# A change to a kernel

A Trainium2 kernel in raw Bass. Each change is traced through the code before it is run; then its result is given, and at the end why.

## The inputs

From the reference program:

~~~python
kernel_name = 'mk_vit_tower_cls_d1_tok_img768_r4_59e121'
~~~

The reference program's inputs, by name, type and shape:

~~~text
x: float32 [4, 3, 512, 192]
cls_tok: float32 [1, 1, 192]
L0_tok_freq_bands: float32 [6]
L0_tok_W: float32 [192, 6912]
L0_attn_norm1_w: float32 [192]
L0_attn_norm2_w: float32 [192]
L0_attn_wq: float32 [192, 512]
L0_attn_wk: float32 [192, 512]
L0_attn_wv: float32 [192, 192]
L0_attn_wo: float32 [192, 192]
L0_attn_bo: float32 [192]
L0_attn_u_param: float32 [8, 64]
L0_attn_v_param: float32 [8, 64]
L0_attn_w_pos: float32 [8, 64, 32]
L0_attn_w1: float32 [192, 384]
L0_attn_b1: float32 [384]
L0_attn_w2: float32 [384, 192]
L0_attn_b2: float32 [192]
L0_ffn_W1_w: float32 [192, 576]
L0_ffn_W1_b: float32 [576]
L0_ffn_W2_w: float32 [192, 192]
L0_ffn_W2_b: float32 [192]
L0_ffn_r_w: float32 [192, 8]
L0_ffn_r_b: float32 [8]
L0_ffn_fc_w: float32 [8, 192, 768]
L0_ffn_fc_b: float32 [8, 768]
L0_ffn_proj_w: float32 [8, 768, 192]
L0_ffn_proj_b: float32 [8, 192]
L0_ffn_ln1_w: float32 [192]
L0_ffn_ln1_b: float32 [192]
L0_ffn_ln2_w: float32 [192]
L0_ffn_ln2_b: float32 [192]
~~~

## The kernel

This version passes the check below. Parts that the changes do not touch are left out, as marked.

~~~python
from contextlib import ExitStack
import math
import numpy as np
import concourse.bass as bass
from concourse import mybir
ALU = mybir.AluOpType
ACT = mybir.ActivationFunctionType
AX = mybir.AxisListType
F32 = mybir.dt.float32
F32R = mybir.dt.float32r
BF16 = mybir.dt.bfloat16
U32 = mybir.dt.uint32
I32 = mybir.dt.int32
B = 4
N = 512
L = N + 1
D = 192
DC = D // 2
BANDS = 6
XK = 3 * D
PADL = L + 1
HALF = PADL // 2
PADX = PADL + 2
WINS = 2 * B
TOK = B * PADL
TILE = 112
TILES = [(t * TILE, min(TILE, L - t * TILE)) for t in range(5)]
NT = len(TILES)
WROWS = 112
H1, DK1, DV1, NPOS = 8, 64, 24, 32
REACH = 256
CHUNK, CHUNKS = 171, 3
POSW = (CHUNK - 1) * (CHUNKS - 1) + CHUNK
H2, DH2 = 12, 16
G4 = 4
VW = 32
FF1 = 2 * D
EXPERTS, TOPK, HID = 8, 2, 4 * D
HC = HID // 128
NO_SIGN = 0x7FFFFFFF
TWO_PI = 6.283185307179586
EPS = 1e-5
BIG = 1e30
GROUPS = [(c0, 2, f) for c0 in (0, 2) for f in range(BANDS)] + [(4, 1, j) for j in range(BANDS // 2)]
UNITS = [(c0 + i, f) for c0, n, f in GROUPS for i in range(n)]
NE = len(GROUPS)
NU = len(UNITS)
BLOCKS = ((0, 128), (128, 64))
class Shared:
# ... lines 50 to 55 stand in the diff
    x_in, w_in = [sem(f"x_in{c}") for c in range(5)], [sem(f"w_in{g}") for g in range(NE)]
    raw_in = [sem(f"raw_in{g}") for g in range(NE)]
    freq_in, ident_in, cls_in, zeroed = sem("freq_in"), sem("ident_in"), sem("cls_in"), sem("zeroed")
    consts_set, edges_set = sem("consts_set"), sem("edges_set")
    rounded, turn_done, aturn_done = sem("rounded"), sem("turn_done"), sem("aturn_done")
    sin_done, cos_done, feat_free, passed = sem("sin_done"), sem("cos_done"), sem("feat_free"), sem("turns_passed")
    w_hi, w_lo, hi_done, lo_done = sem("w_hi"), sem("w_lo"), sem("hi_done"), sem("feat_lo")
    pairs = [g for g in range(NE) if GROUPS[g][1] == 2]
    NPAIR = len(pairs)
    sums_done, tokens_done, stated, aggregated = sem("sums_done"), sem("tokens_done"), sem("stated"), sem("aggregated")
    rooted, inverted, y_ready, h1_ready = sem("rooted"), sem("inverted"), sem("y_ready"), sem("h1_ready")
    h1_flipped, h1_out, kept = sem("h1_flipped"), sem("h1_out"), sem("kept")
    cls_stated, cls_rooted, cls_rows, cls_flipped, cls_cols_set, cls_set = (
        sem("cls_stated"), sem("cls_rooted"), sem("cls_rows"), sem("cls_flipped"), sem("cls_cols_set"), sem("cls_set"))
    attn_in, merge_in, merged, merged_out = sem("attn_in"), sem("merge_in"), sem("merged"), sem("merged_out")
    rows_in, base_set = sem("rows_in"), sem("base_set")
    h1_hi, x_first_in, attn_raw_in, attn_hi, attn_lo, merged_hi = (
        sem("h1_hi"), sem("x_first_in"), sem("attn_raw_in"), sem("attn_hi"), sem("attn_lo"), sem("merged_hi"))
    last_group = [max(g for g, (c0, n, _) in enumerate(GROUPS) if c0 <= c < c0 + n) for c in range(5)]
    first_unit = [sum(n for _, n, _ in GROUPS[:g]) for g in range(NE)]
    with ExitStack() as ctx:
        sb = lambda n, sh, dt=F32: ctx.enter_context(nc.sbuf_tensor(n, sh, dt))
        sb("place_rest", [128, 12 * 2 * D - 3 * PADX])
        place = s.place
        raw = place[:, :].rearrange("p (g j n) -> p g j n", g=NPAIR, j=2)
        raw_q, raw_k = (place[:, 2 * H1 * DK1 * i:2 * H1 * DK1 * (i + 1)].rearrange("p (c n) -> p c n", c=2) for i in range(2))
        raw_v = place[:, 4 * H1 * DK1:4 * H1 * DK1 + 2 * H1 * DV1].rearrange("p (c n) -> p c n", c=2)
        x = sb("x", [128, 5, N])
        w = sb("w", [128, 2 * NE, D])
        h1x, h1_stored = s.h1x, s.h1_stored
        feat = sb("feat", [128, NF, 2, 2, N])
        w_parts = sb("w_parts", [128, NPAIR, 2, 2, D], F32R)
        parts = sb("parts", [128, NF, 2, 2, N], F32R)
        near = sb("near", [128, NF, 2, N], I32)
        turn = sb("turn", [128, NF, 2, N])
# ... lines 91 to 112 left out
        def _(sp):
# ... lines 114 to 116 left out
            for g in range(NE):
# ... lines 118 to 124 left out
                if g == 1:
                    sp.dma_start(s.ident[:, :], s.d["ident"]).then_inc(ident_in, 16)
# ... lines 127 to 172 left out
        def _(pool):
# ... lines 174 to 184 left out
        def _(dve):
            dve.memset(half_pi[:, :], TWO_PI / 4).then_inc(consts_set, 1)
            dve.memset(eps[:, 0:1], EPS).then_inc(consts_set, 1)
            dve.memset(eps[:, 1:2], EPS * EPS).then_inc(consts_set, 1)
# ... lines 189 to 292 left out
            def cls_norm():
# ... lines 294 to 296 left out
                for k, row in enumerate((s.y_cls[:, :], cls_row[:, 1, :])):
# ... lines 298 to 347 left out
        def _(act):
# ... lines 349 to 371 left out
            def take_h1(i):
                act.wait_ge(h1_stored, i * 16 + 16)
                for c, (_, rows) in enumerate(BLOCKS):
# ... lines 375 to 380 left out
            act.wait_ge(consts_set, 3)
# ... lines 382 to 411 left out
        def _(pe):
# ... lines 413 to 455 left out
            def turn_over(i, src, out, ready, flipped, free, freed):
                pe.wait_ge(free, freed)
                for c, (c0, rows) in enumerate(BLOCKS):
                    for m in range(4):
                        if c == 0:
                            pe.wait_ge(ready, i * 4 + m + 1)
                        mm = pe.transpose(out[c][0:rows, 128 * m:128 * m + 128], src[:, m, c0:c0 + rows], s.ident[:, :])
# ... lines 463 to 466 left out
                for g in range(NE - NF, NE):
                    pe.wait_ge(sin_done, b * NE + g + 1)
                    pe.wait_ge(cos_done, b * NE + g + 1)
                for m in range(4):
                    for g in range(NE - NF, NE):
                        for j in range(2):
                            mm = pe.matmul(sums[m][:, 0:D], feat[:, g % NF, j, 0, 128 * m:128 * m + 128], w[:, 2 * g + j, :],
                                           start=False, stop=g == NE - 1 and j == 1)
                    mm.then_inc(sums_done, 1)
            def image(b, first, last=False):
                for g in range(NE - NF if last else NE):
                    group(b, g, first)
                    if not first and g == 6:
                        turn_h1(b - 1)
                    if first and g == 10:
                        pe.wait_ge(ident_in, 16)
                        pe.wait_ge(cls_rows, 2)
                        for c, (c0, rows) in enumerate(BLOCKS):
                            mm = pe.transpose(cls_flip[0:rows, c:c + 1], cls_row[:, 1, c0:c0 + rows], s.ident[0:1, 0:1])
                        mm.then_inc(cls_flipped, 1)
            image(0, True)
            pe.wait_ge(cls_cols_set, 2)
            with pe.Fori(1, B - 1) as b:
                image(b, False)
            image(B - 1, False, last=True)
            last_groups(B - 1)
            pe.wait_ge(merge_in, 48)
            pe.wait_ge(tokens_done, 4 * B)
            for c in range(2):
                for h in range(H1):
                    pe.matmul(s.bank[c][:, NPOS * h:NPOS * h + NPOS], wqT[:, h, c, :], wpos[:, h, :], start=True, stop=True)
            for h in range(H1):
                r = NPOS * (h % G4)
                mm = pe.matmul(s.bank[2][r:r + NPOS, h // G4:h // G4 + 1], wpos[:, h, :], vT[:, h:h + 1], start=True, stop=True,
# ... lines 501 to 506 stand in the diff
    LAG = 4
    LATE = 3
    RT, MR, TT = 4, 5, LATE + 1
    SLOTS = G4 + 1
    FIRST_SUM = G4 * NT + LATE
    SUMMING = {FIRST_SUM: (0, 1), FIRST_SUM + 1: (2, 3), FIRST_SUM + 2: (4,), FIRST_SUM + 3: (5, 6), FIRST_SUM + 4: (7, 8, 9)}
    SUMMED = {NT: 0, 2 * NT: 1}
    score_pair = lambda g: g % 2
    slot = lambda h: h if h < SLOTS else h - SLOTS
    by_vector = lambda g: g in (4, 6, 8) or g > AHEAD + 2 and g % 2 == 1
    vector_parts = lambda n: sum(by_vector(g) for g in range(n))
    scalar_parts = lambda n: n - vector_parts(n)
    RING = s.RING
    sem = lambda n: s.sem(f"a_{n}")
    (table_set, image_in, made, hi_done, prod_free, repeated_h, repeated_l, part1, rest1, part2, part3, stacked) = (
        sem("table_set"), sem("image_in"), sem("made"), sem("hi_done"),
        sem("prod_free"), sem("repeated_h"), sem("repeated_l"), sem("part1"), sem("rest1"), sem("part2"), sem("part3"),
        [sem(f"stacked{i}") for i in range(2)])
    (pos_done, pos_out_a, pos_out_d, scores_done, biased, exp_done, flipped, put_a, put_d) = (
        sem("pos_done"), sem("pos_out_a"), sem("pos_out_d"), sem("scores_done"), sem("biased"), sem("exp_done"),
        sem("flipped"), sem("put_a"), sem("put_d"))
    passed, cls_kept = sem("passed"), sem("cls_kept")
    stored, bias_in = [sem(f"stored{i}") for i in range(RING)], [sem(f"bias_in{i}") for i in range(MR)]
    (total_inv, weighed, values_done, values_out, wo_done, image_done, pad_set) = (
        sem("total_inv"), sem("weighed"), sem("values_done"), sem("values_out"), sem("wo_done"), sem("image_done"),
        sem("pad_set"))
    PRODS = [("p", 0), ("p", 1), ("q", 0), ("k", 0), ("v", (0, 1)), ("v", (2, 3)), ("v", (4,))] + [
        (k, p) for p in range(1, H1 // 2) for k in "qk"]
    EARLY = 4
    EARLY_TILES = {NG - 10: 0, NG - 7: 1, NG - 4: 2}
    LAST_EARLY = EARLY - 1
    early_pair = lambda n, first: (3, 1, 0, 2)[n] if first else 2
    late_pair = lambda n: (3, 1, 0, 3, 1, 0, 1, 2, 3)[n - EARLY]
    last_late = lambda n, pair: max([m for m in range(EARLY, n) if late_pair(m) == pair], default=None)
    BEHIND = ((5, 0), (5, 1), (6, 0), (7, 0), (7, 1), (8, 0), (8, 1), (9, 0), (9, 1), (10, 0))
    after_product = lambda n, w: [g for g, place in enumerate(BEHIND) if place == (n, w)]
    NP = len(PRODS)
    first_parts = lambda n: sum({"v": 0, "p": 1}.get(kind, 2) for kind, _ in PRODS[:n])
    NHI = first_parts(NP)
    with ExitStack() as ctx:
# ... lines 547 to 573 left out
        def _(sp):
# ... lines 575 to 620 left out
        def _(pool):
# ... lines 622 to 649 left out
        def _(pe):
            def product(i, n, pair, between=lambda w: None, windows=(0, 1)):
                kind, p = PRODS[n]
                wt = {"p": wqpos, "q": wq, "k": wk, "v": wv}[kind]
                for w in windows:
                    out = pairs[pair][w]
                    if kind != "v" or w < len(p):
                        for t, (weight, c, part) in enumerate(((0, 0, 0), (0, 0, 1), (1, 0, 0), (0, 1, 2), (1, 1, 2))):
# ... lines 658 to 666 left out
            def image(b, more):
# ... lines 668 to 675 left out
                def position(g):
                    h, t = divmod(g, NT)
                    i0, r = TILES[t]
                    if g == 0:
                        pe.wait_ge(prod_free, b * NP + EARLY)
                    else:
                        wait_position_out(g)
                    if g == AHEAD:
                        pe.wait_ge(prod_free, b * NP + last_late(NP, 2) + 1)
# ... lines 685 to 690 left out
                def score(g):
                    h, t = divmod(g, NT)
                    i0, r = TILES[t]
                    if g < 2:
                        pe.wait_ge(prod_free, b * NP + last_late(NP, score_pair(g)) + 1)
# ... lines 696 to 705 left out
                def flip(g):
                    i0, r = TILES[g % NT]
                    pe.wait_ge(weighed, b * NG + g + 1)
                    if g == 0:
                        pe.wait_ge(prod_free, (b + 1) * NP)
                    for jb in range(NT):
                        if g >= 1 and jb in (0, 3):
                            pe.wait_ge(put_d if jb else put_a, b * NG + g)
                        mm = pe.transpose(pairs[3][jb // 3][0:TILE, TILE * (jb % 3):TILE * (jb % 3) + r],
                                          scores[0:r, g % TT, TILE * jb:TILE * jb + TILE], s.ident[0:r, 0:r])
                    mm.then_inc(flipped, 1)
                def values(hg, w, jb, tiles):
# ... lines 718 to 726 left out
                    for k in range(G4):
                        h = hg * G4 + k
                        mm = pe.matmul(out[VW * k:VW * k + VW, 0:HALF], v[0:rows, jb, VW * h:VW * h + VW],
                                       probsT[0:rows, slot(h), jb, w * HALF:w * HALF + HALF],
                                       start=jb == 0, stop=jb == NT - 1, skip_group_check=True)
# ... lines 732 to 740 left out
                def late_product(n):
                    if n == EARLY:
                        pe.wait_ge(prod_free, EARLY)
# ... lines 744 to 747 left out
                    else:
                        pe.wait_ge(prod_free, b * NP + last_late(n, late_pair(n)) + 1)
# ... lines 750 to 753 left out
                def early_product(n, w):
                    if w == 0 and n:
                        pe.wait_ge(prod_free, b * NP + NP + n)
                    elif w == 0:
                        pe.wait_ge(image_in, b * 16 + 16)
                        wait_position_out(NG)
                    elif n == 0:
                        pe.wait_ge(values_out, b * 4 + 2)
                    product(b + 1, n, early_pair(n, False), windows=(w,))
                for n in range(EARLY, NP):
                    late_product(n)
                for g in range(NG):
                    score(g)
                    if g >= LATE:
                        flip(g - LATE)
                    if g + AHEAD < NG:
                        position(g + AHEAD)
                    for n in SUMMING.get(g, ()):
                        values(0, n // NT, n % NT, G4 * NT)
                    for w in range(2):
                        if more and g - w in EARLY_TILES:
                            early_product(EARLY_TILES[g - w], w)
                if more:
                    early_product(LAST_EARLY, 0)
                flip(NG - 3)
                if more:
                    early_product(LAST_EARLY, 1)
                flip(NG - 2)
                for jb in range(NT):
                    values(1, 0, jb, NG - 2)
                flip(NG - 1)
                project(0)
                for jb in range(NT):
                    values(1, 1, jb, NG)
                project(1)
# ... lines 789 to 797 stand in the diff
            def take(i, n, pair, heads=(0, 1)):
                kind, p = PRODS[n]
                whole = psum2(pair)
                if kind == "v":
                    return
                act.wait_ge(made, i * NP + n + 1)
                if kind == "p":
                    if not isinstance(i, int):
                        act.wait_ge(stacked[p], 16 * 3 * G4 * i)
                    act.activation(halves(parts[:, p, 0, :]), whole, ACT.Identity, bias=s.v_cols[:, p:p + 1]).then_inc(hi_done, 1)
                    return
                for e in heads:
                    h = 2 * p + e
                    dst, src = (q if kind == "q" else kh)[0:DK1, h, 0:PADL], whole[DK1 * e:DK1 * e + DK1]
                    if kind == "q":
                        act.activation(halves(dst), src, ACT.Identity, bias=s.u_cols[DK1 * e:DK1 * e + DK1, h:h + 1]).then_inc(hi_done, 1)
                    else:
                        act.copy(halves(dst), src).then_inc(hi_done, 1)
            def repeat(i, n):
                kind, p = PRODS[n]
                if kind == "k":
                    for e in range(2):
                        h = 2 * p + e
                        act.wait_ge(hi_done, i * NHI + first_parts(n) + e + 1)
                        act.copy(kh[DK1:128, h, 0:PADL], kh[0:DK1, h, 0:PADL].bitcast(F32)).then_inc(repeated_h, 1)
            def second_part(i, p):
                act.wait_ge(rest1, i * 2 + p + 1)
                act.copy(parts[:, p, 1, :], rest[:, :]).then_inc(part2, 1)
            def image(b, more):
                def position_out(g):
                    act.wait_ge(pos_done, b * NG + g + 1)
                    if g >= RT:
                        x = (g - RT) % RING
                        act.wait_ge(stored[x], 16 * (b * (NG // RING) + (g - RT) // RING + 1))
                    act.copy(*position_row(g)).then_inc(pos_out_a, 1)
# ... lines 833 to 896 left out
            act.activation(s.idle[:, :], s.ident[:, 0:1], ACT.Sqrt)
        @block.vector
        def _(dve):
            dve.tensor_copy(table[:, :], s.raw_table).then_inc(table_set, 1)
            dve.wait_ge(pad_set, 7)
            def take(i, n, pair):
# ... lines 903 to 905 left out
                if kind == "v":
                    for w, t in enumerate(p):
# ... lines 908 to 910 left out
                    out.then_inc(prod_free, 1)
                elif kind == "p":
# ... lines 913 to 920 left out
                    dve.sem_inc(prod_free, 1)
                else:
# ... lines 923 to 935 left out
                    if kind == "q":
                        out.then_inc(prod_free, 1)
                        return
                    dve.wait_ge(s.lo_done, i * H1 + 2 * p + 2)
                    dve.sem_inc(prod_free, 1)
# ... lines 941 to 1021 left out
class GlobalNorm:
    def __init__(self, nc, s, ctx, tag, weight, bias):
        sem = lambda n: s.sem(f"{tag}_{n}")
        sb = lambda n, sh: ctx.enter_context(nc.sbuf_tensor(f"{tag}_{n}", sh, F32))
# ... lines 1026 to 1035 left out
    def tensor(self, pe):
        for c, (_, n) in enumerate(BLOCKS):
# ... lines 1038 to 1040 left out
        for c, (_, n) in enumerate(BLOCKS):
# ... lines 1042 to 1068 left out
def tail_phase(nc, s):
    sem = lambda n: s.sem(f"t_{n}")
    norm2_in, rows_in, chan_in, late_in, h_in = sem("norm2_in"), sem("rows_in"), sem("chan_in"), sem("late_in"), [sem(f"h_in{b}") for b in range(B)]
    consts_set, based, cls_based = sem("consts_set"), sem("based"), sem("cls_based")
# ... lines 1073 to 1084 left out
    c_made, c_out, c_squared, c_rooted, c_inverted, c_scaled, c_flipped1, c_x_hi, c_x_lo = (
        sem("c_made"), sem("c_out"), sem("c_squared"), sem("c_rooted"), sem("c_inverted"), sem("c_scaled"), sem("c_flipped1"),
        sem("c_x_hi"), sem("c_x_lo"))
    c_up_done, c_gelu_done, c_hidden_hi, c_hidden_lo, c_down_done, c_added, c_stated, c_rooted4, c_inverted4, c_z_ready, c_flipped2, c_z_out = (
        sem("c_up_done"), sem("c_gelu_done"), sem("c_hidden_hi"), sem("c_hidden_lo"), sem("c_down_done"), sem("c_added"),
        sem("c_stated"), sem("c_rooted4"), sem("c_inverted4"), sem("c_z_ready"), sem("c_flipped2"), sem("c_z_out"))
    stated, aggregated = sem("stated"), sem("aggregated")
    MC, DA = FF1 // 128, D + 1
    TERMS = ((0, 0), (0, 1), (1, 0))
    SCALE = -1.0 / float(np.sqrt(np.float32(L)))
    block_rows = lambda k: slice(DC * k, DC * k + DC + k)
    with ExitStack() as ctx:
        sb = lambda n, sh, dt=F32: ctx.enter_context(nc.sbuf_tensor(f"t_{n}", sh, dt))
        w1, w2 = s.m_w1[0:DC + 1], s.m_w2
        w1_parts, w2_parts = sb("w1_parts", [DC + 1, 2, 2, FF1], F32R), sb("w2_parts", [128, 2, MC, D], F32R)
# ... lines 1100 to 1103 left out
        whole, hidden = sb("whole", [128, 2, MC, N // 2]), sb("hidden", [128, 2, 2, MC, N // 2], F32R)
# ... lines 1105 to 1118 left out
        c_x = sb("c_x", [DC + 1, 2, 2, B], F32R)
        c_whole, c_hidden = sb("c_whole", [128, MC, B]), sb("c_hidden", [128, 2, MC, B], F32R)
# ... lines 1121 to 1124 left out
        UP, DOWN, CHAIN, P0, P1 = (0, 1), 2, 3, (4, 5), (6, 7)
        CHAINS = (3, 2, 0, 1)
        flip_pair = lambda b, c: P0 if b >= 2 and c else P1
        bank = s.bank
        block = ctx.enter_context(nc.Block(no_gpsimd_drain=True))
        @block.sync
        def _(sp):
# ... lines 1132 to 1151 left out
        def _(pool):
            consts = ((eps[:, :], EPS), (ones_row[:, :], 1.0), (x[DC:DC + 1, :, 0].bitcast(F32), 1.0), (x[DC:DC + 1, :, 1].bitcast(F32), 0.0),
                      (c_x[DC:DC + 1, 0].bitcast(F32), 1.0), (c_x[DC:DC + 1, 1].bitcast(F32), 0.0),
# ... lines 1155 to 1157 left out
            for n, (ap, value) in enumerate(consts):
                if n == 6:
                    pool.wait_ge(c_out, 1)
                    pool.wait_ge(rows_in, 32)
                    pool.tensor_tensor(s.h_cls[:, :], s.h_cls[:, :], c_y[:, :], ALU.add).then_inc(cls_based, 1)
                    pool.wait_ge(cls_based, 1)
                    pool.tensor_tensor(s.h_cls[:, :], s.h_cls[:, :], b2_rows[0:B, :], ALU.add).then_inc(cls_based, 1)
                    pool.wait_ge(cls_based, 2)
                pool.memset(ap, value).then_inc(consts_set, 1)
                pool.wait_ge(consts_set, n + 1)
        @block.tensor
        def _(pe):
            def cls_project():
                for hg in range(2):
                    pe.matmul(bank[DOWN][0:B, 0:D], s.on_cls[:, hg, :], s.wo[:, hg, :], start=hg == 0, stop=False)
                pe.wait_ge(consts_set, 2)
                pe.matmul(bank[DOWN][0:B, 0:D], ones_row[:, :], s.y_cls[:, :], start=False, stop=True).then_inc(c_made, 1)
            def flip1(b):
                for c in range(2):
                    for m in range(4):
                        if c == 0:
                            pe.wait_ge(scaled, b * 4 + m + 1)
                        mm = pe.transpose(bank[P0[c]][0:DC, 128 * m:128 * m + 128], yn[:, m, DC * c:DC * c + DC], s.ident[:, :])
                    mm.then_inc(flipped1, 1)
            def cls_flip1():
                pe.wait_ge(c_scaled, 1)
                for c in range(2):
                    mm = pe.transpose(bank[CHAIN][0:DC, B * c:B * c + B], c_yn[:, DC * c:DC * c + DC], s.ident[0:B, 0:B])
                mm.then_inc(c_flipped1, 1)
            def up(b, w):
                n = 2 * b + w
                pe.wait_ge(x_lo, b * 2 + 2)
                for m in range(MC):
                    if n * MC + m >= 2:
                        pe.wait_ge(gelu_done, n * MC + m - 1)
                    for t, (pw, px) in enumerate(TERMS):
                        for c in range(2):
# ... lines 1195 to 1213 stand in the diff
                                           start=m == t == 0, stop=m == MC - 1 and t == 2)
                mm.then_inc(down_done, 1)
            def cls_down():
                pe.wait_ge(c_hidden_lo, 1)
                for m in range(MC):
                    for t, (ph, pw) in enumerate(TERMS):
                        mm = pe.matmul(bank[CHAIN][0:B, 0:D], c_hidden[:, ph, m, :], w2_parts[:, pw, m, :], start=m == t == 0,
                                       stop=m == MC - 1 and t == 2)
                mm.then_inc(c_down_done, 1)
            def cls_flip2():
                pe.wait_ge(c_z_ready, 1)
                for c, (c0, n) in enumerate(BLOCKS):
                    mm = pe.transpose(bank[CHAIN][0:n, B * c:B * c + B], c_z[:, c0:c0 + n], s.ident[0:B, 0:B])
                mm.then_inc(c_flipped2, 1)
            def gram_of(b):
                pe.wait_ge(z_ready, b * 4 + 4)
                for k in range(2):
                    out = bank[CHAINS[b]][0:DC + k, DA * k:DA * k + DA]
                    for m in range(4):
                        pe.matmul(out, z_tok[:, b, m, block_rows(k)], z_tok[:, b, m, :], start=m == 0, stop=False)
                    mm = pe.matmul(out, c_mask[:, b, block_rows(k)], c_z[:, :], start=False, stop=True)
                mm.then_inc(gram_done, 1)
            def flip2(b):
                pe.wait_ge(z_ready, b * 4 + 4)
                for c, (c0, n) in enumerate(BLOCKS):
                    for m in range(4):
                        mm = pe.transpose(bank[P1[c]][0:n, 128 * m:128 * m + 128], z_tok[:, b, m, c0:c0 + n], s.ident[:, :])
                    mm.then_inc(flipped2, 1)
            def keys_of(b):
                pe.wait_ge(gram_out, b + 1)
                for i in range(2):
                    for k in range(2):
                        mm = pe.matmul(bank[CHAINS[b]][0:DC + i, D * i:D * i + D], gram[0:DC + k, b % 2, k, block_rows(i)], cw1[0:DC + k, k, D:2 * D],
                                       start=k == 0, stop=k == 1)
# ... lines 1248 to 1255 left out
            def turn(b):
                for c in range(2):
                    pe.wait_ge(weighed, b * 2 + c + 1)
                    mm = pe.transpose(bank[CHAINS[b]][0:DC, DC * c:DC * c + DC], weights[:, b % 2, c, :], s.ident[0:DC, 0:DC])
# ... lines 1260 to 1266 left out
                                  start=True, stop=True)
                for c in range(2):
                    mm = pe.matmul(out[0:DC, 2 * D + c:2 * D + c + 1], weightsT[:, b % 2, c, :], cwvT[:, c, 256:257], start=True, stop=True)
                mm.then_inc(mixed, 1)
            def mixed_values(b, c):
                pe.wait_ge(mixed_out, b + 1)
                pe.wait_ge(z_out_a, b + 1)
                pe.wait_ge(z_out_d, b + 1)
                if b or c:
                    pe.wait_ge(o_out, 2 * b + c)
                for w in range(2):
                    for k in range(2):
                        mm = pe.matmul(bank[P0[w]][0:DC, 0:HALF], mix[:, b % 2, k, c, :], zT[:, k, b, HALF * w:HALF * w + HALF],
                                       start=k == 0, stop=k == 1)
                mm.then_inc(o_done, 1)
            def flip3(b, c):
                pe.wait_ge(loaded[b], 32)
                pair = flip_pair(b, c)
                if b < 2 and c:
                    pe.wait_ge(flipped_out_a, b + 1)
                elif b in (1, 2) and not c:
                    pe.wait_ge(flipped_out_d, b)
                elif b == 2:
                    pe.wait_ge(o_out, 2 * B)
                elif b == 3:
                    pe.wait_ge((flipped_out_a, flipped_out_d)[c], b)
                for m in range(4):
                    pe.transpose(bank[pair[m // 2]][0:DC, 128 * (m % 2):128 * (m % 2) + 128], rows[:, b, m, DC * c:DC * c + DC], s.ident[:, :])
                pe.transpose(bank[pair[1]][0:DC, 256:257], last_row[:, b, DC * c:DC * c + DC], s.ident[0:1, 0:1]).then_inc(flipped3, 1)
            def result(b, c, pair):
                pe.wait_ge(flipped_out_a, b + 1)
                pe.wait_ge(flipped_out_d, b + 1)
                for w in range(2):
                    for k in range(2):
                        mm = pe.matmul(bank[pair[w]][:, 0:HALF], cw2[:, k, 128 * c:128 * c + 128], o[:, b % 2, k, w * HALF:w * HALF + HALF],
# ... lines 1302 to 1318 stand in the diff
            pe.wait_ge(c_gelu_done, 1)
            cls_down()
            pe.wait_ge(x_lo, 4)
            flip1(2)
            up(1, 1)
            pe.wait_ge(added_h, 2)
            down(1, 0)
            up(2, 0)
            pe.wait_ge(added_h, 3)
            down(1, 1)
            pe.wait_ge(x_lo, 6)
            flip1(3)
            up(2, 1)
            pe.wait_ge(added_h, 4)
            down(2, 0)
            up(3, 0)
            pe.wait_ge(added_h, 5)
            down(2, 1)
            up(3, 1)
            pe.wait_ge(added_h, 6)
            down(3, 0)
# ... lines 1340 to 1347 stand in the diff
            pe.wait_ge(z_out_a, 1)
            pe.wait_ge(z_out_d, 1)
            flip2(1)
            keys_of(0)
            pe.wait_ge(added_h, 2 * B)
            gram_of(1)
            gates_of(0)
            pe.wait_ge(z_out_a, 2)
            pe.wait_ge(z_out_d, 2)
            flip2(2)
            keys_of(1)
            pe.wait_ge(gelu_done, 2 * B * MC)
            gram_of(2)
            turn(0)
            gates_of(1)
            mix_of(0)
            keys_of(2)
            pe.wait_ge(x_lo, 2 * B)
            mixed_values(0, 0)
            pe.wait_ge(z_out_a, 3)
            pe.wait_ge(z_out_d, 3)
            flip2(3)
            turn(1)
            mixed_values(0, 1)
            mix_of(1)
            gram_of(3)
            mixed_values(1, 0)
            gates_of(2)
            keys_of(3)
            mixed_values(1, 1)
            turn(2)
            pe.wait_ge(z_out_a, 4)
            pe.wait_ge(z_out_d, 4)
            flip3(0, 0)
            mix_of(2)
            flip3(0, 1)
            mixed_values(2, 0)
            gates_of(3)
            pe.wait_ge(consts_set, 11)
            result(0, 0, (2, 3))
            mixed_values(2, 1)
            turn(3)
            pe.wait_ge(added, 1)
            result(0, 1, (2, 3))
            mix_of(3)
            flip3(1, 0)
            mixed_values(3, 0)
            flip3(1, 1)
            mixed_values(3, 1)
            pe.wait_ge(added, 2)
            result(1, 0, (2, 3))
            pe.wait_ge(mixed_out, 4)
            result(1, 1, (0, 1))
            flip3(2, 0)
            flip3(2, 1)
            flip3(3, 0)
            flip3(3, 1)
            pe.wait_ge(added, 3)
            result(2, 0, (2, 3))
            pe.wait_ge(added, 4)
            result(2, 1, (0, 1))
            pe.wait_ge(added, 5)
            result(3, 0, (2, 3))
            pe.wait_ge(added, 6)
            result(3, 1, (0, 1))
        @block.scalar
        def _(act):
            def square(b, into):
                for m in range(4):
                    act.activation(into[:, m, 0:D], s.y[:, b, m, :], ACT.Square, accum_out=ssq[:, b, m:m + 1]).then_inc(squared_a, 1)
            def take_roots(b0, b1):
                act.activation(root[:, b0:b1, :], ssq[:, b0:b1, :], ACT.Sqrt, bias=eps[:, :], scale=1.0 / D).then_inc(rooted, 1)
            def split_x(b):
                for c in range(2):
                    act.wait_ge(flipped1, b * 2 + c + 1)
                    if b >= 2:
                        act.wait_ge(up_done, (b - 1) * 2 * MC)
                    act.activation(x[0:DC, b % 2, 0, c, :], bank[P0[c]][0:DC, :], ACT.Copy, scale=norm2[:, c:c + 1]).then_inc(x_hi, 1)
            def gelu(b, w):
                n = 2 * b + w
                if n >= 2:
                    act.wait_ge(hidden_lo, n - 1)
                for m in range(MC):
                    act.wait_ge(up_done, n * MC + m + 1)
                    act.activation(whole[:, w, m, :], bank[UP[(n * MC + m) % 2]][:, 0:N // 2], ACT.Gelu).then_inc(gelu_done, 1)
                act.wait_ge(gelu_done, (n + 1) * MC)
                if n >= 2:
                    act.wait_ge(down_done, n - 1)
                act.copy(hidden[:, w, 0], whole[:, w]).then_inc(hidden_hi, 1)
            def take_roots4(b0, b1):
# ... lines 1438 to 1471 left out
            act.wait_ge(consts_set, 1)
# ... lines 1473 to 1479 left out
            act.copy(w1_parts[:, 0], w1).then_inc(w_hi, 1)
# ... lines 1481 to 1488 left out
            for c in range(2):
                act.activation(c_x[0:DC, 0, c, :], bank[CHAIN][0:DC, B * c:B * c + B], ACT.Copy, scale=norm2[:, c:c + 1]).then_inc(c_x_hi, 1)
# ... lines 1491 to 1493 left out
            act.wait_ge(c_up_done, 1)
            act.activation(c_whole[:, :, :], bank[CHAIN][:, 0:MC * B].rearrange("p (m n) -> p m n", m=MC), ACT.Gelu).then_inc(c_gelu_done, 1)
# ... lines 1496 to 1538 left out
        def _(dve):
# ... lines 1540 to 1637 left out
            dve.tensor_tensor(w1_parts[:, 1], w1, w1_parts[:, 0].bitcast(F32), ALU.subtract).then_inc(w_lo, 1)
# ... lines 1639 to 1644 left out
            for c in range(2):
                dve.wait_ge(c_x_hi, 2)
                dve.scalar_tensor_tensor(out=c_x[0:DC, 1, c, :], in0=bank[CHAIN][0:DC, B * c:B * c + B], scalar=norm2[:, c:c + 1],
                                         in1=c_x[0:DC, 0, c, :].bitcast(F32), op0=ALU.mult, op1=ALU.subtract).then_inc(c_x_lo, 1)
# ... lines 1649 to 1662 left out
            dve.tensor_tensor(s.h_cls[:, :], bank[CHAIN][0:B, 0:D], s.h_cls[:, :], ALU.add).then_inc(c_added, 1)
# ... lines 1664 to 1681 left out
            dve.wait_ge(consts_set, 8)
# ... lines 1683 to 1690 left out
            for b in range(B):
                masked_row = dve.tensor_scalar(c_mask[:, b, :], c_z[:, :], s.ident[0:B, b:b + 1], None, ALU.mult)
            masked_row.then_inc(c_z_out, 1)
            dve.wait_ge(c_flipped2, 1)
            dve.wait_ge(consts_set, 10)
            dve.tensor_copy(zT[:, 0, :, 0:1], bank[CHAIN][:, 0:B].unsqueeze(2))
            dve.tensor_copy(zT[0:64, 1, :, 0:1], bank[CHAIN][0:64, B:2 * B].unsqueeze(2)).then_inc(c_z_out, 1)
# ... lines 1698 to 1720 left out
            dve.wait_ge(consts_set, 15)
# ... lines 1722 to 1743 left out
def experts_phase(nc, s):
# ... lines 1745 to 1762 left out
    TERMS = ((0, 0), (0, 1), (1, 0))
    UP, OUT = ((0, 1), (2, 3)), ((4, 5), (6, 7))
# ... lines 1765 to 1769 left out
    with ExitStack() as ctx:
# ... lines 1771 to 1790 left out
        def _(sp):
            def expert(b, k):
                return sp.value_load(index[0:1, b * 8 + k:b * 8 + k + 1], min_val=0, max_val=EXPERTS - 1)
            def load(p):
                b, k = divmod(p, TOPK)
                e = expert(b, k)
                if p >= TOPK:
                    sp.wait_ge(w_lo, 3 * (p - TOPK + 1))
                for part, cols in enumerate(HALVES):
                    sp.dma_start(fc[:, k, :, cols], s.d["e_fc"][bass.ds(e, 1), :, :, cols].rearrange("e p c n -> (e p) c n")).then_inc(fc_in[k][part], 16)
                if b == 0:
                    sp.dma_start(fb[:, b, k], s.d["e_fcb"][bass.ds(e, 1)].rearrange("e p c -> (e p) c")).then_inc(fb_first_in[k], 16)
                sp.dma_start(proj[:, k], s.d["e_proj"][bass.ds(e, 1)].rearrange("e p c n -> (e p) c n")).then_inc(proj_in[k], 16)
            sp.wait_ge(indexed, 1)
            for k in range(TOPK):
                load(k)
            sp.wait_ge(indexed, B)
            for b in range(B):
                for k in range(TOPK):
                    e = expert(b, k)
                    sp.dma_start(pb[:, b, k], s.d["e_pb"][bass.ds(e, 1)].rearrange("e p c -> (e p) c")).then_inc(bias_in, 16)
                    if b:
                        sp.dma_start(fb[:, b, k], s.d["e_fcb"][bass.ds(e, 1)].rearrange("e p c -> (e p) c")).then_inc(fb_in, 16)
            for p in range(TOPK, PASSES):
                load(p)
        @block.gpsimd
        def _(pool):
            pool.memset(x[:, :, :, :, PADL:PADL + 2].bitcast(F32), 0.0).then_inc(set_done, 1)
            pool.wait_ge(set_done, 1)
            pool.memset(hidden[:, :, :, PADL:PADL + 2].bitcast(F32), 0.0).then_inc(set_done, 1)
            pool.wait_ge(set_done, 2)
            pool.memset(ones[:, :], 1.0).then_inc(set_done, 1)
            pool.wait_ge(set_done, 3)
        @block.tensor
        def _(pe):
            norm.tensor(pe)
            pe.wait_ge(averaged, 2)
            for b in range(B):
                for c, (_, n) in enumerate(BLOCKS):
# ... lines 1830 to 1835 stand in the diff
                pe.matmul(s.bank[OUT[1][1]][:, 0:8 * B], ones[:, :], both_exps[:, 1, :, :].rearrange("p b n -> p (b n)"), start=True, stop=True).then_inc(spread, 1)
            def up(n):
                b, k, m = split(n)
                if n % (TOPK * HC) == 0:
                    pe.wait_ge(x_hi, 3 * b + 3)
                    pe.wait_ge(x_lo, b + 1)
                if n == 0:
                    pe.wait_ge(block_lo, 1)
                elif n == 1 or m in (0, HC // 2):
                    pe.wait_ge(w_lo, 3 * (n // HC) + 1 + m // (HC // 2))
                if n >= 2:
                    pe.wait_ge(gelu_done, n - 1)
                cols = slice(128 * m, 128 * m + 128)
                for w in range(2):
                    out, tokens = s.bank[UP[n % 2][w]][:, 0:WIDE], slice(w * HALF, w * HALF + WIDE)
                    for t, (pw, px) in enumerate(TERMS):
                        pe.matmul(out, fc_parts[:, k, pw, cols], x[:, b % 2, px, 0, tokens], start=t == 0, stop=False)
                    for px in range(2):
                        mm = pe.matmul(out, fc_stack[:, k, cols], x[:, b % 2, px, 1, tokens], start=False, stop=px == 1)
                mm.then_inc(up_done, 1)
            def down(n, windows=(0, 1)):
                b, k, m = split(n)
                if m == 0:
                    pe.wait_ge(w_lo, 3 * (n // HC) + 3)
                    if n:
                        pe.wait_ge(added, 3 * (n // HC))
                pe.wait_ge(hidden_lo, n + 1)
                for w in windows:
                    tokens = slice(w * HALF, w * HALF + WIDE)
                    for t, (pw, ph) in enumerate(TERMS):
                        pe.matmul(s.bank[OUT[0][w]][:, 0:WIDE], proj_parts[:, k, pw, m, :], hidden[:, ph, m, tokens],
                                  start=m == t == 0, stop=m == HC - 1 and t == 2)
                    for ph in range(2):
                        mm = pe.matmul(s.bank[OUT[1][w]][:, 0:WIDE], proj_stack[:, k, m, :], hidden[:, ph, m, tokens],
                                       start=m == ph == 0, stop=m == HC - 1 and ph == 1)
# ... lines 1871 to 1885 left out
        def _(act):
# ... lines 1887 to 1953 left out
        def _(dve):
# ... lines 1955 to 1977 left out
            def add_biases(b):
                dve.wait_ge(x_lo, b + 1)
                dve.wait_ge(x_hi, 3 * b + 3)
                for c, (_, n) in enumerate(BLOCKS):
# ... lines 1982 to 1987 left out
            def add_out(p):
# ... lines 1989 to 1991 left out
                for i, (c, rows) in enumerate(((0, slice(0, 128)), (1, slice(0, 64)), (1, slice(64, 128)))):
# ... lines 1993 to 2001 left out
            def finish_half(w):
# ... lines 2003 to 2007 left out
                for i, (c, rows) in enumerate(((1, slice(0, 64)), (0, slice(0, 128)), (1, slice(64, 128)))):
# ... lines 2009 to 2018 left out
                if w:
                    for c, (_, n) in enumerate(BLOCKS):
# ... lines 2021 to 2035 left out
            for i, values in enumerate((score, top)):
# ... lines 2037 to 2079 left out
                if k == TOPK - 1:
                    statistics(b, 0)
                    statistics(b, 1)
            dve.wait_ge(aggregated, 2 * B)
def output_phase(nc, s):
    sem = lambda n: s.sem(f"o_{n}")
    normed_a, normed_d, flipped, cls_flipped, summed, cls_summed, stored = (
        sem("normed_a"), sem("normed_d"), sem("flipped"), sem("cls_flipped"), sem("summed"), sem("cls_summed"), sem("stored"))
    BANKS, BANK0, CLS = 5, 3, 2
    with ExitStack() as ctx:
        norm = GlobalNorm(nc, s, ctx, "g2", s.ln2_w, s.ln2_b)
        block = ctx.enter_context(nc.Block(no_gpsimd_drain=True))
        where = [(b, w) for b in range(B) for w in range(2)]
        def store(queue, which):
            for n in which:
                b, w = where[n]
                queue.wait_ge(summed, n + 1)
                i0 = 1 + 256 * w
                queue.dma_start(s.out[b, i0:i0 + 256, :].rearrange("(m p) d -> p m d", p=128), s.h[:, b, 2 * w:2 * w + 2, :]).then_inc(stored, 16)
        @block.vector
        def _(dve):
            norm.vector(dve)
            def normalize(b):
                dve.tensor_scalar(s.yT[0:64, 1, b, :], s.yT[0:64, 1, b, :], norm.scale[0:64, 1:2], norm.shift[0:64, 1:2],
                                  ALU.mult, ALU.add).then_inc(normed_d, 1)
            normalize(0)
            for n, (b, w) in enumerate(where):
                if w == 0 and b + 1 < B:
                    normalize(b + 1)
                dve.wait_ge(flipped, n + 1)
                h = s.h[:, b, 2 * w:2 * w + 2, :]
                dve.tensor_tensor(h, s.bank[BANK0 + n % BANKS][:, 0:2 * D].rearrange("p (m n) -> p m n", m=2), h, ALU.add).then_inc(summed, 1)
            dve.wait_ge(cls_flipped, 1)
            dve.tensor_tensor(s.h_cls[:, :], s.bank[CLS][0:B, 0:D], s.h_cls[:, :], ALU.add).then_inc(cls_summed, 1)
# ... lines 2114 to 2119 stand in the diff
                if n >= BANKS:
                    pe.wait_ge(summed, n - BANKS + 1)
                for i in range(2):
                    i0 = 1 + 256 * w + 128 * i
                    for c, (c0, _) in enumerate(BLOCKS):
                        mm = pe.transpose(s.bank[BANK0 + n % BANKS][:, D * i + c0:D * i + c0 + 128], s.yT[:, c, b, i0:i0 + 128], s.ident[:, :])
                mm.then_inc(flipped, 1)
            for c, (c0, rows) in enumerate(BLOCKS):
                mm = pe.transpose(s.bank[CLS][0:B, c0:c0 + rows], s.yT[0:rows, c, :, 0:1].rearrange("p b n -> p (b n)"), s.ident[0:rows, 0:rows])
            mm.then_inc(cls_flipped, 1)
        @block.scalar
        def _(act):
            norm.scalar(act)
            act.wait_ge(norm.shifted, 1)
            for b in range(B):
                act.activation(s.yT[:, 0, b, :], s.yT[:, 0, b, :], ACT.Identity, bias=norm.shift[:, 0:1],
                               scale=norm.scale[:, 0:1]).then_inc(normed_a, 1)
            store(act, range(1, 2 * B, 2))
        @block.sync
        def _(sp):
            store(sp, range(0, 2 * B, 2))
            sp.wait_ge(cls_summed, 1)
            sp.dma_start(s.out[:, 0, :], s.h_cls[:, :]).then_inc(stored, 16)
            sp.wait_ge(stored, 16 * (2 * B + 1))
def program(nc, d):
    with ExitStack() as ctx:
        s = Shared()
        s.d, s.out = d, d["out"]
        sb = lambda n, sh, dt=F32: ctx.enter_context(nc.sbuf_tensor(n, sh, dt))
        in_use = []
        def semaphore(name):
            in_use.append(nc.alloc_semaphore(name=name))
            return in_use[-1]
        def free_semaphores():
# ... lines 2154 to 2157 left out
        s.psum = ctx.enter_context(nc.psum_tensor("psum", [128, 8, 512], F32))
        s.bank = [s.psum[:, i, :] for i in range(8)]
        s.ident = sb("ident", [128, 128])
# ... lines 2161 to 2189 left out
def position_table():
# ... lines 2191 to 2200 left out
    for c, k in enumerate(starts):
        t[:, :, (CHUNK - 1) * c:(CHUNK - 1) * c + CHUNK] = whole[:, k:k + CHUNK]
    return t.reshape(3 * NPOS, POSW + 1)
def layouts(i):
# ... lines 2205 to 2216 left out
    for u, (c, f) in enumerate(UNITS):
# ... lines 2218 to 2276 left out
    a["ident"] = np.eye(128, dtype=f32)
# ... lines 2278 to 2290 left out
~~~

## The check

Each version is built for the chip and then run in the instruction-level simulator with its race detector on. The run must end, and the outputs must be finite and agree with the reference within bounds. A version can fail by a data race, a semaphore race, a deadlock, NaN or inf, wrong values, a read of memory that it has not written, or a refusal by the build. The simulator fills memory that was never written with NaN and refuses most reads of bytes that still belong to an earlier tile.

## Change 1, to the kernel above

~~~diff
--- before.py
+++ after.py
@@ -50,6 +50,9 @@
     pass
 def stand_alone(eng, passed):
     eng.sem_inc(passed, 1)
+def keep_warm(pe, s, bank, n):
+    for _ in range(n):
+        pe.matmul(s.bank[bank][:, 384:512], s.ident[:, :], s.ident[:, :], start=True, stop=True, skip_group_check=True)
 def embed_phase(nc, s):
     NF = 3
     sem = s.sem
@@ -501,6 +504,7 @@
                                skip_group_check=True)
             mm.then_inc(merged, 1)
             turn_h1(B - 1)
+            keep_warm(pe, s, 3, 6)
 def attention_phase(nc, s):
     NG = H1 * NT
     AHEAD = 10
@@ -789,9 +793,12 @@
             for n in range(EARLY):
                 product(0, n, early_pair(n, True))
             pe.sem_inc(image_done, 2)
+            pe.wait_ge(prod_free, 1)
+            keep_warm(pe, s, 7, 16)
             with pe.Fori(0, B - 1) as b:
                 image(b, True)
             image(B - 1, False)
+            keep_warm(pe, s, 4, 8)
             pe.wait_ge(image_done, 2 * (B + 1))
         @block.scalar
         def _(act):
@@ -1195,19 +1202,22 @@
                             mm = pe.matmul(bank[UP[(n * MC + m) % 2]][:, 0:N // 2], w1_parts[0:DC + c, pw, c, 128 * m:128 * m + 128],
                                            x[0:DC + c, b % 2, px, c, N // 2 * w:N // 2 * w + N // 2], start=t == c == 0, stop=t == 2 and c == 1)
                     mm.then_inc(up_done, 1)
-            def cls_up():
-                pe.wait_ge(c_x_lo, 2)
-                pe.wait_ge(consts_set, 6)
-                for m in range(MC):
-                    for t, (pw, px) in enumerate(TERMS):
-                        for c in range(2):
-                            mm = pe.matmul(bank[CHAIN][:, B * m:B * m + B], w1_parts[0:DC + c, pw, c, 128 * m:128 * m + 128],
-                                           c_x[0:DC + c, px, c, :], start=t == c == 0, stop=t == 2 and c == 1)
-                mm.then_inc(c_up_done, 1)
+            def cls_up(m):
+                if m == 0:
+                    pe.wait_ge(c_x_lo, 2)
+                    pe.wait_ge(consts_set, 6)
+                for t, (pw, px) in enumerate(TERMS):
+                    for c in range(2):
+                        mm = pe.matmul(bank[CHAIN][:, B * m:B * m + B], w1_parts[0:DC + c, pw, c, 128 * m:128 * m + 128],
+                                       c_x[0:DC + c, px, c, :], start=t == c == 0, stop=t == 2 and c == 1)
+                if m == MC - 1:
+                    mm.then_inc(c_up_done, 1)
             def down(b, w):
                 n = 2 * b + w
                 pe.wait_ge(hidden_lo, n + 1)
                 for j in range(2):
+                    if n == 0 and j:
+                        cls_up(1)
                     for m in range(MC):
                         for t, (ph, pw) in enumerate(TERMS):
                             mm = pe.matmul(bank[DOWN][:, D * j:D * j + D], hidden[:, w, ph, m, 128 * j:128 * j + 128], w2_parts[:, pw, m, :],
@@ -1302,17 +1312,20 @@
                                        start=k == 0, stop=k == 1)
                 mm.then_inc(out_done, 1)
             cls_project()
+            keep_warm(pe, s, 7, 6)
             flip1(0)
             cls_flip1()
+            keep_warm(pe, s, 7, 8)
             pe.wait_ge(w_lo, 1)
             pe.wait_ge(consts_set, 4)
             up(0, 0)
             flip1(1)
             up(0, 1)
-            cls_up()
+            cls_up(0)
             pe.wait_ge(w_lo, 2)
             pe.wait_ge(c_out, 1)
             down(0, 0)
+            cls_up(2)
             up(1, 0)
             pe.wait_ge(added_h, 1)
             down(0, 1)
@@ -1340,8 +1353,10 @@
             pe.wait_ge(added_h, 7)
             down(3, 1)
             pe.wait_ge(c_added, 1)
+            keep_warm(pe, s, 0, 2)
             cls_flip2()
             flip2(0)
+            keep_warm(pe, s, 0, 4)
             pe.wait_ge(chan_in, 16 * 5)
             pe.wait_ge(c_z_out, 2)
             gram_of(0)
@@ -1830,6 +1845,7 @@
                     mm = pe.matmul(s.bank[2][0:1, EXPERTS * b:EXPERTS * b + EXPERTS], mean[0:n, c, b:b + 1], s.e_rw[0:n, c, :],
                                    start=c == 0, stop=c == 1)
             mm.then_inc(scores_done, 1)
+            keep_warm(pe, s, 5, 16)
             def spread_gates():
                 pe.wait_ge(set_done, 3)
                 pe.wait_ge(gated, 1)
@@ -2114,6 +2130,7 @@
         @block.tensor
         def _(pe):
             norm.tensor(pe)
+            keep_warm(pe, s, 0, 5)
             for n, (b, w) in enumerate(where):
                 pe.wait_ge(normed_a, b + 1)
                 pe.wait_ge(normed_d, b + 1)
~~~

### Trace

1. Hunks in order.
   - New `keep_warm`: n fp32 matmuls of `s.ident` by `s.ident` into columns 384:512 of one bank, `start=True, stop=True`.
   - Embed: bank 3, 6 times, after `turn_h1(B - 1)`.
   - Attention: a PE wait `prod_free >= 1`, bank 7 16 times before the loop, and bank 4 8 times after the last image.
   - Tail: `cls_up` becomes `cls_up(m)`. Trip 0 stays after `up(0, 1)`, trip 1 moves inside `down(0, 0)`, and trip 2 follows `down(0, 0)`.
   - Tail warmers: bank 7 (6 and 8) and bank 0 (2 and 4).
   - Experts: bank 5, 16 times after `scores_done`. Output: bank 0, 5 times after `norm.tensor(pe)`.

2. Operand legality. `s.ident` is [128, 128] F32 in SBUF. The output is 128 partitions by 128 fp32, bytes 1536 to 2048 of one 2 KiB bank. The moving width of 128 is within 512. TensorE writes PSUM only, so this is legal. No buffer is added. The first read of `s.ident` in embed follows `pe.wait_ge(ident_in, 16)` at g == 10 of the first image, on PE itself. One DMA feeds that semaphore, so 16 means it has landed.

3. What a warmer damages. The Trainium skill's PSUM page says a start matmul clears the written bits of the whole bank in the quadrants touched, not the data. An open accumulation in that bank would therefore break, even outside columns 384:512. An access by ScalarE or VectorE in the same bank and quadrant at that time would also collide. Each site needs both questions asked.

4. Embed, bank 3. Before it stand `pe.wait_ge(tokens_done, 4 * B)`, the merge matmuls into `s.bank[0]`, `[1]`, `[2]`, and `turn_h1(B - 1)`. The merge results may still be under copy, but they lie in banks 0 to 2. `last_groups` closes the sums with `stop=g == NE - 1 and j == 1`, and the tokens wait counts 16 for 4 images of 4. If bank 3 holds a sum, the readers counted by `tokens_done` are past. Whether `turn_h1` writes bank 3 depends on a left-out allocation; the printed lines show no conflict.

5. Attention, first site. Products 0 to 3 go to pairs 3, 1, 0, 2 by `early_pair(n, True)`. Product 0 is `("p", 0)`. Its take on ScalarE reads the pair into `parts`, and the vector side ends with `dve.sem_inc(prod_free, 1)`. Is a count of 1 the release of pair 3? `late_product` uses the same count, `last_late(...) + 1`, as release of a pair, so 1 stands for product 0. The printed increments of `prod_free` are all on the vector engine, hence one producer. The pair-to-bank map is left out; with consecutive pairs, bank 7 is the second window of pair 3, the pair just released. The next writer, product 4 with `late_pair(4)` = 3, is later on PE, where matmuls complete in program order. The new wait cannot lock: product 0 is already issued, and its take does not need `image(0)`.

6. Attention, last site, bank 4. With consecutive pairs this is `pairs[2][0]`. `early_product` for n == 0 waits `wait_position_out(NG)` for window 0 and `values_out` for window 1, so window 0 appears to be the position bank. In the last image `more` is False and that wait is never called. Are position reads then unordered? The last one, g = 39, feeds a stored row, then `bias_in`, `biased`, the exponent and `weighed`. `flip(NG - 1)` waits `weighed >= b * NG + 40` before the warmer. By the names of that chain the read is past. Where `project` writes is left out. A project result in bank 4 would be under read until `image_done`, but no printed line puts it there. This remains an open point.

7. Tail, bank 7. `P1 = (6, 7)`, first used by `flip2(0)`, much later on PE. Printed tail work before it uses banks 2 (`DOWN`), 3 (`CHAIN`), 4 and 5 (`P0`), 0 and 1 (`UP`). No read of bank 7 is possible at either site within this block.

8. `cls_up` values. MC = 384 / 128 = 3. Trips write columns 0:4, 4:8 and 8:12 of bank 3. Each trip starts at t == c == 0 and stops at t == 2, c == 1, so no trip is open when the next clears bits. Trip 0 waits `c_x_lo >= 2`; the vector engine waited `c_x_hi >= 2` first, so both reads of the flipped columns 0:8 are over. Trips 1 and 2 follow in PE order. `w1_parts` is covered by `w_lo >= 1`. Between the trips PE writes bank 2 only, so bank 3 is undisturbed. `mm` inside `cls_up` is local, so `down_done` still attaches to the last matmul of `down`. The insertion sits between j = 0, closed at m == 2 and t == 2, and the opening of j = 1.

9. Deadlock from the later `c_up_done`. It now needs `down(0, 0)`, hence `hidden_lo >= 1`, `w_lo >= 2`, `c_out >= 1`. ScalarE stops at `act.wait_ge(c_up_done, 1)`. Is gelu(0, 0) ahead of that stop? In the former order `up(0, 1)` at m = 2 waited `gelu_done >= 1 * 3 + 2 - 1` = 4 before `cls_up`, so gelu(0, 0) and the first part of gelu(0, 1) must already precede that wait. `hidden_hi` for n = 0 is therefore issued. The vector engine must make `hidden_lo` 1 before waiting for the hidden class parts; that order is left out, with nothing printed to oppose it. On the other side, `up(1, 0)` at m = 2 needs `gelu_done >= 7`, which needs ScalarE past the class gelu if that comes first; `cls_up(2)` stands before `up(1, 0)`, so it is satisfied.

10. Consumers. The class gelu reads `0:MC * B` of bank 3 after `c_up_done`, now attached to trip 2, the last. `cls_down` rewrites bank 3 after `c_gelu_done`. Pool's n == 6 step waits `c_out`, while `cls_up(0)` needs only `consts_set` 6, so no cycle there.

11. Tail, bank 0. The up tiles run 0 to 23; tile 22 is the last in bank 0. `down(3, 1)` waits `hidden_lo >= 8`, which needs the split of n = 7, whose ScalarE copy waits `gelu_done >= 24`. All reads of bank 0 are over before `keep_warm(pe, s, 0, 2)`. The next use is `gram_of(2)`, `CHAINS[2]` = 0, later on PE, opened with start. Both tail sites are closed.

12. Experts, bank 5. Scores lie in bank 2 and the first printed use of bank 5 is `down`, as `OUT[0][1]`, opened with start. Spread uses bank 7. No open group is there in the printed lines; the norm's banks are left out, but `averaged >= 2` follows the norm.

13. Output, bank 0. Printed banks are 3 to 7 and 2 for the class row. GlobalNorm may use 0 or 1. It has two loops over blocks; a result of the second in bank 0 could be under a vector read when the warmer writes. The lines that name its banks are left out, so this is undecided, not a finding.

14. Weighing. The reordered class projection keeps its groups, semaphores and data, and the tail warmers are closed by `hidden_lo` and unused banks. The riskiest new accesses are bank 4 after `project(1)` and bank 0 after `norm.tensor(pe)`, both resting partly on unseen bank maps; for the former position reads, `pe.wait_ge(weighed, b * NG + g + 1)` closes. No printed line yields a fault, so the forecast is a pass.

Verdict before the run: it passes the check (chance of passing: 71 in 100).

### Result

The version passed the check. It also gave the right result on a Trainium2 chip.

## Why change 1 passed

A near version failed with a data race:

~~~text
PsumBankConflict: PSUM bank conflict (core 0): PE WRITE(psum) and the earlier Activation READ(psum) both use PSUM bank 7, partitions 0-31, and nothing orders them: the earlier instruction is Activation instruction #203 and engine PE is only synchronized with Activation instructions through #202.
Prior Instruction I-5931 : ACT Activation wait:S[a_made]>=1 out=[dt.bfloat16@a_parts_set:[[3084, 128], [1, 514]]] in=[dt.float32@psum_set+3072:[[4096, 128], [512, 2], [1, 257]], dt.float32@v_cols_set:[[2, 128], [1, 1]], 1, 0] func=ActivationFunctionType.Identity  update:S[a_hi_done]++1
[cut]
~~~

From that version to this one:

~~~diff
--- before.py
+++ after.py
@@ -505,5 +505,5 @@
             mm.then_inc(merged, 1)
             turn_h1(B - 1)
-            keep_warm(pe, s, 7, 6)
+            keep_warm(pe, s, 3, 6)
 def attention_phase(nc, s):
     NG = H1 * NT
@@ -794,5 +794,6 @@
                 product(0, n, early_pair(n, True))
             pe.sem_inc(image_done, 2)
-            keep_warm(pe, s, 7, 14)
+            pe.wait_ge(prod_free, 1)
+            keep_warm(pe, s, 7, 16)
             with pe.Fori(0, B - 1) as b:
                 image(b, True)
@@ -1413,5 +1414,4 @@
             pe.wait_ge(mixed_out, 4)
             result(1, 1, (0, 1))
-            keep_warm(pe, s, 0, 8)
             flip3(2, 0)
             flip3(2, 1)
~~~

The easiest place to break was the warmer into bank 7 before the attention loop. The near message gives bank 7 to product 0's output: ScalarE reads `psum_set+3072` with step 512, count 2. 3072 / 512 is bank 6, so banks 6 and 7 are pair 3, and `early_pair(0, True)` is 3. That read is the `Identity` activation on `a_made` >= 1.

In the near version `keep_warm(pe, s, 7, 14)` followed `pe.sem_inc(image_done, 2)` with no wait covering that activation, so the PE write and the read were unordered. The message says PE was synchronized only through Activation #202, and the read is #203. Columns 384:512 lie beyond the 257 read, but the PSUM page applies the rule per bank and quadrant, whatever the columns.

This version adds `pe.wait_ge(prod_free, 1)`. The vector engine raises `prod_free` for a "p" product by `dve.sem_inc(prod_free, 1)` at the end of its take; that this follows the ScalarE read rests on left-out lines, and the pass supports it. The near version also had bank 7 after `turn_h1(B - 1)` and a bank 0 warmer after `result(1, 1, (0, 1))`; the message names neither, and no run here shows whether the latter was at fault.

The trace in hindsight. Step 5 decided it: it asked whether count 1 releases pair 3 and tied that to the new wait. The place it assumed for pair 3, banks 6 and 7, is confirmed by the message.



Steps 4, 6, 12 and 13 rested on left-out lines: where `turn_h1` writes, where `project` writes, and which banks `GlobalNorm` uses. Step 9 left the vector order open. The pass shows no conflict or hang there in the simulator, and the chip run gave the right result. Recounts hold: MC is 384 / 128 = 3, up tiles 0 to 23 with tile 22 last in bank 0, `gelu_done` 4 and 7, and 16 for `tokens_done`.

To carry over. When dummy matmuls are added to a PSUM bank, find the last ScalarE or VectorE reader of any column of that bank and quadrant, and check that a PE wait before them covers that reader.
